# A change to a kernel

A Trainium2 kernel in raw Bass. Each change is traced through the code before it is run; then its result is given, and at the end why.

## The inputs

The reference program's inputs, by name, type and shape:

~~~text
x: float32 [4, 2048, 512]
ctx_1024: float32 [4, 77, 512]
mask_BxS2_bf0: bool [4, 77]
mask_BxS2_bk1: bool [4, 77]
g_xattn: float32 [2]
g_ffn: float32 [2]
L0_xattn_conv_w: float32 [4, 512, 512]
L0_xattn_conv_b: float32 [512]
L0_ffn_weight: float32 [512, 512]
L0_ffn_bias: float32 [512]
L1_xattn_U_w: float32 [512, 512]
L1_xattn_D_param: float32 [1, 512]
L1_ffn_Wr: float32 [512, 8]
L1_ffn_W1: float32 [8, 512, 2048]
L1_ffn_W2: float32 [8, 2048, 512]
~~~

## The kernel

This version passes the check below. Parts that the changes do not touch are left out, as marked.

~~~python
from contextlib import ExitStack
import concourse.bass as bass
from concourse import mybir
F32 = mybir.dt.float32
F32R = mybir.dt.float32r
BF16 = mybir.dt.bfloat16
FP8 = mybir.dt.float8e4
I32 = mybir.dt.int32
U8 = mybir.dt.uint8
ALU = mybir.AluOpType
ACT = mybir.ActivationFunctionType
AX = mybir.AxisListType
P = 128
EPS = 1e-5
def ds(start, size):
    return bass.ds(start, size)
def flamingo_two_layers(nc, x, ctx, kmask, g_xattn, g_ffn, conv_w, conv_b, ffn_w, ffn_b, u_w, d_param,
                        wr, w1, w2, out):
    B, S, D = x.shape
    L = ctx.shape[1]
    E, _, F = w1.shape
    RATE = conv_w.shape[0]
    KB = D // P
    T = 4
    G = T * P
    NG = B * S // G
    NQ = S // G
    N = B * S
    HALF = S // 2
    TC = (L - RATE) // RATE + 1
    CW = TC * RATE
    KEEP_A = HALF - TC
    BLK = 32
    NB = D // BLK
    CAP = int(1.25 * N / E)
    CT = CAP // P
    NC = E * CT
    CH = 2
    CN = CH * P
    FB = F // P
    KC = CAP // CN
    MAXC = E * KC
    RING = 8
    assert NQ == 4 and KB == 4 and B * TC <= P and D == 512 and CAP % CN == 0
    comp_d = nc.dram_tensor("comp_d", [B * TC, D], F32, kind="Internal").ap()
    uq_d = nc.dram_tensor("uq_d", [B, P, 2 * KB * L], F32, kind="Internal").ap()
    cx_d = nc.dram_tensor("cx_d", [B, L, 2 * D], F32, kind="Internal").ap()
    t_d = nc.dram_tensor("t_d", [N + 1, D], F32, kind="Internal").ap()
    x3_d = nc.dram_tensor("x3_d", [N + 1, D], F32, kind="Internal").ap()
    slot_d = nc.dram_tensor("slot_d", [P * NC, 2], F32, kind="Internal").ap()
    xf = x.rearrange("b s d -> (b s) d")
    of = out.rearrange("b s d -> (b s) d")
    top = ExitStack()
    with top:
        def mem(stack):
            return lambda name, shape, dt: stack.enter_context(nc.sbuf_tensor(name, shape, dt))
        def sem(name):
            return top.enter_context(nc.semaphore(name))
        ready = sem("ready")
        settled_at = {e: sem("settled_" + e.name.lower()) for e in (nc.gpsimd.engine, nc.vector.engine, nc.tensor.engine,
                                                                    nc.sync.engine, nc.scalar.engine)}
        def settled(eng):
            eng.sem_inc(settled_at[eng.engine], 1)
        sb = mem(top)
        bank = [top.enter_context(nc.psum_tensor(f"bank{i}", [P, 512], F32)) for i in range(8)]
# ... lines 66 to 79 left out
        mg = tb("mg", [P, NQ * T], F32)
        ng = tb("ng", [P, NQ * T], F32)
# ... lines 82 to 93 left out
        with setup:
# ... lines 95 to 133 left out
            DVE_STEPS = ["zero", "gbias", "kmf", "maskb", "kfree", "anyk", "anyi", "anyr", "gx",
# ... lines 135 to 142 left out
            PE_STEPS = ["anyk", *[f"uw{k}" for k in range(KB)], *[f"cxT{k}" for k in range(KB)],
# ... lines 144 to 146 left out
            ACT_STEPS = [*[f"cxhi{b}" for b in range(B)], "xln", "xrs", *[f"uw{k}" for k in range(KB)],
# ... lines 148 to 153 left out
            POOL_STEPS = 14
            block = setup.enter_context(nc.Block())
            @block.sync
            def _(sp):
# ... lines 158 to 171 left out
                sp.wait_ge(k_dve, dve_at["zero"])
                sp.dma_start(t_d[N:N + 1, :], zrow[:, :]).then_inc(w_init, 16)
                sp.dma_start(x3_d[N:N + 1, :], zrow[:, :]).then_inc(w_init, 16)
                sp.wait_ge(k_pool, POOL_STEPS)
                sp.dma_start(slot_d.rearrange("(p c) w -> p (c w)", p=P),
# ... lines 177 to 192 left out
            def _(pool):
# ... lines 194 to 197 left out
                pool.memset(ones[:, :], 1.0).then_inc(k_pool, 1)
                pool.memset(mg[:, :], 1.0).then_inc(k_pool, 1)
                pool.memset(counts[:, :], 0.0).then_inc(k_pool, 1)
                pool.memset(eps[:, :], EPS).then_inc(k_pool, 1)
# ... lines 202 to 217 left out
            def _(act):
# ... lines 219 to 225 left out
                act.wait_ge(k_dve, dve_at[f"xmv{B - 1}"])
                act.activation(xln[:, :], xmv[:, :, 1], ACT.Ln, bias=eps[0:CW, :]).then_inc(k_act, 1)
                act.wait_ge(k_act, act_at["xln"])
                act.activation(xrs[:, :], xln[:, :], ACT.Exp, scale=-0.5).then_inc(k_act, 1)
                for k in range(KB):
                    act.wait_ge(k_pe, pe_at[f"uw{k}"])
# ... lines 232 to 244 left out
                def transposes(step, pieces):
                    for dst, src in pieces:
                        last = pe.transpose(bank[bank_of[step]][:, dst], src, ident[0:src.shape[0], 0:src.shape[0]])
                    last.then_inc(k_pe, 1)
# ... lines 249 to 289 left out
                def step(name, instruction):
                    instruction.then_inc(k_dve, 1)
                    done[0] += 1
                    assert dve_at[name] == done[0], name
                def after(name):
                    dve.wait_ge(k_dve, dve_at[name])
# ... lines 296 to 328 left out
                step("ng", dve.tensor_scalar(ng[:, :], nmask[:, :], 1.0, gates[:, 0:1], ALU.add, ALU.mult))
                step("mg", dve.tensor_scalar(mg[:, :], nmask[:, :], -1.0, gates[:, 0:1], ALU.mult, ALU.mult))
# ... lines 331 to 364 left out
        X = tb("X", [P, T * T, D], F32)
        xs = tb("xs", [P, T, D], F32)
        n1 = tb("n1", [P, T, D], F32)
        q8 = tb("q8", [P, T, D], FP8)
        xdT_hi = tb("xdT_hi", [P, KB, G], F32R)
        xdT_lo = tb("xdT_lo", [P, KB, G], F32R)
        n2 = tb("n2", [P, T, D], F32)
        n2T_hi = tb("n2T_hi", [P, KB, G], F32R)
        n2T_lo = tb("n2T_lo", [P, KB, G], F32R)
# ... lines 374 to 382 left out
        x3 = tb("x3", [P, 2 * T, D], F32)
        tt = tb("tt", [P, T, D], F32)
        tT = tb("tT", [P, KB, G], F32)
        y = tb("y", [P, T, D], F32)
        def small(name, *shape, dt=F32):
            return tb(name, [P, *shape], dt)
        ln = {}
# ... lines 390 to 392 left out
        a_sc, a_m, y_sc, y_nb = small("a_sc", T), small("a_m", T), small("y_sc", T), small("y_nb", T)
# ... lines 394 to 402 left out
        s_xs, s_x, s_uq, s_cx, s_t, s_x3, s_y, s_slot = (sem("s_" + n) for n in ("xs", "x", "uq", "cx", "t", "x3", "y", "slot"))
        g_x1, g_xb, g_xd = (sem("g_" + n) for n in ("x1", "xb", "xd"))
        a_u, a_n1, a_bh, a_n2, a_ch, a_uh, a_st, a_al, a_th, a_tt, a_tT, a_re, a_y = (
            sem("a_" + n) for n in ("u", "n1", "bh", "n2", "ch", "uh", "st", "al", "th", "tt", "tT", "re", "y"))
        p_bt, p_bm, p_ct, p_cu, p_cs, p_cr, p_ca, p_co, p_dt, p_dl, p_dp = (
            sem("p_" + n) for n in ("bt", "bm", "ct", "cu", "cs", "cr", "ca", "co", "dt", "dl", "dp"))
        v_ln = {k: sem(f"v_ln_{k}") for k in "abcd"}
        a_rs = {k: sem(f"a_rs_{k}") for k in "abcd"}
        v_ab, v_s, v_q, v_bl, v_x2, v_cl, v_ul = (sem("v_" + n) for n in ("ab", "s", "q", "bl", "x2", "cl", "ul"))
        v_sm, v_scf, v_tl, v_x3, v_ys = (sem("v_" + n) for n in ("sm", "scf", "tl", "x3", "ys"))
        v_r, v_oh, v_pp, v_fl, v_pay, v_tok, v_flat = (sem("v_" + n) for n in ("r", "oh", "pp", "fl", "pay", "tok", "flat"))
        LN = 2 * T + 1
        b_bt, b_bm, b_ct, b_cu, b_s, b_co, b_d, b_sm = bank
        l_banks = (b_bm, b_ct)
        n_banks = (b_ct, b_bm)
        u_banks = (b_cu, b_bt)
        q_banks = (b_bt, b_cu)
# ... lines 420 to 422 left out
        def wait(eng, s, value):
            if isinstance(value, int) and value <= 0:
                assert value == 0
                return
            eng.wait_ge(s, value)
        STAGES = 6
        STEPS = NG + STAGES - 1
        def groups(t):
            if not isinstance(t, int):
                return tuple(t - n if n else t for n in range(STAGES))
            return tuple(t - n if 0 <= t - n < NG else None for n in range(STAGES))
        def pipeline(eng, body):
            for t in range(STAGES):
                body(*groups(t))
            with eng.Fori(STAGES, NG) as t:
                body(*groups(t))
            for t in range(NG, STEPS):
                body(*groups(t))
# ... lines 441 to 443 left out
        def _(sp):
            def rows(r0, n):
                return xf[ds(r0, n), :]
            def load_group(b, q):
                g = b * NQ + q
                r = b * S + q * G
                shift = TC if q < 2 else L
                wait(sp, s_xs, 48 * g)
                wait(sp, g_x1, g)
                settled(sp)
                sp.dma_start(xs[:, 0:T - 1, :],
                             rows(r + shift, G - P).rearrange("(j p) d -> p j d", p=P)).then_inc(s_xs, 16)
                m = {1: KEEP_A - (HALF - P), 3: (S - L) - (S - P)}.get(q, P // 2)
                sp.dma_start(xs[0:m, T - 1, :], rows(r + shift + G - P, m)).then_inc(s_xs, 16)
                rest = {1: comp_d[ds(b * TC, TC), :], 3: ctx.rearrange("b l d -> (b l) d")[ds(b * L, L), :]}
                sp.dma_start(xs[m:P, T - 1, :],
                             rest.get(q, None) if q in rest else rows(r + shift + G - P + m, P - m)).then_inc(s_xs, 16)
                wait(sp, s_x, 16 * g)
                settled(sp)
                if not isinstance(g, int) or g >= T:
                    wait(sp, v_x3, T * (g - 3))
                    settled(sp)
                sp.dma_start(X[:, q * T:q * T + T, :], rows(r, G).rearrange("(j p) d -> p j d", p=P)).then_inc(s_x, 16)
            def load_keys(b):
                wait(sp, p_cs, NQ * b)
                settled(sp)
                sp.dma_start(uq[:, :, :, :].bitcast(F32).rearrange("p w k l -> p (w k l)"),
                             uq_d.rearrange("b p c -> (b p) c")[ds(b * P, P), :]).then_inc(s_uq, 16)
            def load_values(b):
                wait(sp, p_co, NQ * b * T)
                settled(sp)
                sp.dma_start(cxb[:, :, :].bitcast(F32).rearrange("l w d -> l (w d)"),
                             cx_d.rearrange("b l c -> (b l) c")[ds(b * L, L), :]).then_inc(s_cx, 16)
            def batch(b):
                load_group(b, 0)
                load_group(b, 1)
                load_group(b, 2)
                load_keys(b)
                load_group(b, 3)
                load_values(b)
            batch(0)
            with sp.Fori(1, B) as b:
                batch(b)
            sp.wait_ge(s_t, 16 * NG)
            sp.wait_ge(s_x3, 16 * NG)
            sp.wait_ge(s_y, 16 * NG)
            sp.wait_ge(s_slot, 16 * T * NG)
        @block.gpsimd
        def _(pool):
            def scatter_slots(g):
                wait(pool, v_flat, g + 1)
                settled(pool)
                for j in range(T):
                    pool.indirect_dma_start(
                        out=slot_d, out_offset=bass.IndirectOffsetOnAxis(ap=flat[:, j:j + 1], axis=0),
                        in_=pay[:, j, :], in_offset=None, bounds_check=P * NC - 1, oob_is_err=False).then_inc(s_slot, 16)
            def body(z, a, b, c, d, e):
                if a is not None:
                    r = (a % T) * T
                    wait(pool, s_x, 16 * (a + 1))
                    wait(pool, a_u, T * (a + 1))
                    settled(pool)
                    pool.tensor_tensor(X[:, ds(r, T), :], X[:, ds(r, T), :], xs[:, :, :], ALU.add).then_inc(g_x1, 1)
                if e is not None and (not isinstance(e, int) or e >= 1):
                    scatter_slots(e - 1)
                if a is not None:
# ... lines 510 to 512 left out
                    pool.tensor_tensor(X[:, ds(r, T), :], X[:, ds(r, T), :],
                                       gbias[:, :].unsqueeze(1).to_broadcast([P, T, D]), ALU.add).then_inc(g_xb, 1)
                    for j in range(T):
                        wait(pool, v_q, T * a + j + 1)
# ... lines 517 to 524 left out
        def _(act):
            def rstd(kind, g):
                _, mv, rs, _ = ln[kind]
                wait(act, v_ln[kind], (LN + 2 * (kind == "a")) * g + 2 * T)
                act.activation(lv[kind][:, :], mv[:, :, 1], ACT.Ln, bias=eps[:, :]).then_inc(a_rs[kind], 1)
                wait(act, a_rs[kind], 2 * g + 1)
                act.activation(rs[:, :], lv[kind][:, :], ACT.Exp, scale=-0.5).then_inc(a_rs[kind], 1)
            def normed(kind, dst, src, s):
                for j in range(T):
                    act.activation(dst[:, j, :], src(j), ACT.Identity, bias=ln[kind][3][:, j:j + 1],
                                   scale=ln[kind][2][:, j:j + 1]).then_inc(s, 1)
            def body(z, a, b, c, d, e):
                def turned_hi(dst, banks, turned, g, s, free, first, end):
                    if g is None:
                        return
                    if first == 0:
                        wait(act, free, KB * g)
                    for j in range(first, end):
                        wait(act, turned, T * g + j + 1)
                        act.activation(dst[:, :, j * P:j * P + P],
                                       banks[j % 2][:, :].rearrange("p (k i) -> p k i", k=KB), ACT.Copy).then_inc(s, 1)
                def up(h):
                    if c is None:
                        return
                    wait(act, p_cu, KB * c + h + 1)
                    if h == 0:
                        wait(act, p_cs, c)
                    act.activation(up_hi[:, h, :], u_banks[h % 2][:, :], ACT.Relu).then_inc(a_uh, 1)
                def turned_input(j):
                    if e is None:
                        return
                    if j == 0:
                        wait(act, p_dl, e)
                    wait(act, p_dt, T * e + j + 1)
                    act.activation(tT[:, :, j * P:j * P + P], b_d[:, :].rearrange("p (k i) -> p k i", k=KB),
                                   ACT.Copy).then_inc(a_tT, 1)
                if e is not None:
                    rstd("d", e)
                    er = e * G
                    xe = (e % 2) * T
                if d is not None:
                    wait(act, v_sm, 4 * d + 2)
                    act.activation(al[:, :, :], sc[:, :, :], ACT.Exp).then_inc(a_al, 1)
                if e is not None:
                    wait(act, v_ln["d"], LN * (e + 1))
                    wait(act, s_t, 16 * e)
                    wait(act, p_dt, T * e)
                    settled(act)
                    normed("d", tt, lambda j: x3[:, ds(xe + j, 1), :], a_tt)
                if d is not None:
                    wait(act, p_ca, d + 1)
                    wait(act, p_co, T * d)
                    act.activation(alT_hi[:, :], b_s[0:L, :], ACT.Copy).then_inc(a_th, 1)
                turned_input(0)
                turned_input(1)
                if a is not None:
                    rstd("b", a)
                    wait(act, v_ln["b"], LN * (a + 1))
                    wait(act, p_bt, T * a)
                    normed("b", n1, lambda j: X[:, ds((a % T) * T + j, 1), :], a_n1)
                turned_input(2)
                turned_input(3)
                up(0)
                if b is not None:
                    rstd("c", b)
                up(1)
                if b is not None:
                    wait(act, v_ln["c"], LN * (b + 1))
                    wait(act, p_ct, T * b)
                    normed("c", n2, lambda j: X[:, ds((b % T) * T + j, 1), :], a_n2)
                if e is not None:
                    wait(act, v_r, 7 * e + 2)
                    act.activation(re_[:, :, :], rd[:, :, :], ACT.Exp).then_inc(a_re, 1)
                    wait(act, a_tt, T * (e + 1))
                    act.dma_start(t_d[ds(er, G), :].rearrange("(j p) e -> p j e", p=P), tt[:, :, :]).then_inc(s_t, 16)
                    act.dma_start(x3_d[ds(er, G), :].rearrange("(j p) e -> p j e", p=P),
                                  x3[:, ds(xe, T), :]).then_inc(s_x3, 16)
                up(2)
                up(3)
                turned_hi(n2T_hi, n_banks, p_ct, b, a_ch, p_cu, 0, 2)
                if e is not None:
                    wait(act, v_ys, 2 * (e + 1))
                    wait(act, s_y, 16 * e)
                    settled(act)
                    for j in range(T):
                        act.activation(y[:, j, :], x3[:, ds(xe + j, 1), :], ACT.Identity, bias=y_nb[:, j:j + 1],
                                       scale=y_sc[:, j:j + 1]).then_inc(a_y, 1)
                    wait(act, a_y, T * (e + 1))
                    act.dma_start(of[ds(er, G), :].rearrange("(j p) e -> p j e", p=P), y[:, :, :]).then_inc(s_y, 16)
                turned_hi(n2T_hi, n_banks, p_ct, b, a_ch, p_cu, 2, T)
                if z is not None:
                    rstd("a", z)
                    wait(act, v_ln["a"], (LN + 2) * (z + 1))
                    for j in range(T):
                        act.activation(xs[:, j, :], xs[:, j, :], ACT.Identity, bias=ln["a"][3][:, j:j + 1],
                                       scale=a_sc[:, j:j + 1]).then_inc(a_u, 1)
                if c is not None:
                    wait(act, p_cs, c + 1)
                    wait(act, p_cr, c)
                    act.activation(sT[:, :], b_s[0:L, :], ACT.Identity, bias=maskb[:, ds(c, 1)]).then_inc(a_st, 1)
                turned_hi(xdT_hi, q_banks, p_bt, a, a_bh, p_bm, 0, T)
            pipeline(act, body)
        @block.tensor
        def _(pe):
            def product(dst, terms):
                for n, (l, r) in enumerate(terms):
                    last = pe.matmul(dst, l, r, start=(n == 0), stop=(n == len(terms) - 1))
                return last
            def split_terms(l_hi, l_lo, r_hi, r_lo):
                return [(l_hi, r_hi), (l_hi, r_lo), (l_lo, r_hi)]
            def turn(dst_bank, src, j):
                for k in range(KB):
                    last = pe.transpose(dst_bank[:, k * P:k * P + P], src[:, j, k * P:k * P + P], ident[:, :])
                return last
            def body(z, a, b, c, d, e):
# ... lines 640 to 646 left out
                def linear(j):
                    if b is None:
                        return
                    if j == 0:
                        wait(pe, v_cl, T * b)
                    wait(pe, v_bl, T * b + j + 1)
                    if j >= 2:
                        wait(pe, v_x2, T * b + j - 1)
# ... lines 655 to 659 left out
                def attend(j):
                    if d is None:
                        return
                    if j == 0:
                        wait(pe, v_tl, d + 1)
                        wait(pe, s_cx, 16 * (d // NQ + 1))
                    wait(pe, v_x3, T * d + j)
                    js = slice(j * P, j * P + P)
                    product(b_co[:, :], split_terms(alT_hi[:, js], alT_lo[:, js], cxb[:, 0, :], cxb[:, 1, :])
                            ).then_inc(p_co, 1)
                def project(h):
                    if c is None:
                        return
                    if h == 0:
                        wait(pe, v_cl, T * (c + 1))
                    if h >= 2:
                        wait(pe, v_ul, KB * c + h - 1)
                    hs = slice(h * P, h * P + P)
                    product(u_banks[h % 2][:, :],
                            [term for k in range(KB) for term in
                             split_terms(uw_hi[:, k, hs], uw_lo[:, k, hs], n2T_hi[:, k, :], n2T_lo[:, k, :])]
                            ).then_inc(p_cu, 1)
                def turn_normed(j):
                    if b is not None:
                        wait(pe, a_n2, T * b + j + 1)
                        if j < 2:
                            wait(pe, v_x2, T * b + 3 + j)
                        else:
                            wait(pe, v_cl, T * b + j - 1)
                        turn(n_banks[j % 2], n2, j).then_inc(p_ct, 1)
                def turn_quantised(j):
                    if a is not None:
                        wait(pe, g_xd, T * a + j + 1)
                        if j < 2:
                            if c is not None:
                                wait(pe, v_ul, KB * c + 3 + j)
                        else:
                            wait(pe, v_bl, T * a + j - 1)
                        turn(q_banks[j % 2], n1, j).then_inc(p_bt, 1)
                def turn_input(j):
                    if e is not None:
                        wait(pe, a_tt, T * e + j + 1)
                        wait(pe, a_tT, T * e + j)
                        turn(b_d, tt, j).then_inc(p_dt, 1)
                linear(0)
                if d is not None:
# ... lines 706 to 759 left out
        def _(dve):
            def moments(kind, g, src):
                st_, mv, _, _ = ln[kind]
                s, per = v_ln[kind], LN + 2 * (kind == "a")
                settled(dve)
                for j in range(T):
                    dve.bn_stats(st_[:, j, :], src(j)).then_inc(s, 1)
                for j in range(T):
                    wait(dve, s, per * g + j + 1)
                    settled(dve)
                    dve.bn_aggr(mv[:, j, :], st_[:, j, :]).then_inc(s, 1)
            def shift(kind, g):
                _, mv, rs, nb = ln[kind]
                wait(dve, a_rs[kind], 2 * (g + 1))
                dve.scalar_tensor_tensor(out=nb[:, :], in0=mv[:, :, 0], scalar=-1.0, in1=rs[:, :],
                                         op0=ALU.mult, op1=ALU.mult).then_inc(v_ln[kind], 1)
            def body(z, a, b, c, d, e):
                def tile_of(g, j):
                    return X[:, ds((g % T) * T + j, 1), :]
                def add_linear(j):
                    if b is None:
                        return
                    if j == 0:
                        wait(dve, g_xb, b + 1)
                    wait(dve, p_bm, T * b + j + 1)
                    xb = tile_of(b, j).rearrange("p o d -> p (o d)")
                    dve.scalar_tensor_tensor(out=xb, in0=l_banks[j % 2][:, :], scalar=gates[:, 2:3], in1=xb,
                                             op0=ALU.mult, op1=ALU.add).then_inc(v_x2, 1)
                def add_attention(j):
                    if d is None:
                        return
                    if j == 0:
                        wait(dve, v_scf, d + 1)
                        if not isinstance(d, int) or d >= 2:
                            wait(dve, s_x3, 16 * (d - 1))
                            wait(dve, a_y, T * (d - 1))
                    wait(dve, p_co, T * d + j + 1)
                    xb = tile_of(d, j).rearrange("p o d -> p (o d)")
                    dve.scalar_tensor_tensor(out=x3[:, ds((d % 2) * T + j, 1), :].rearrange("p o d -> p (o d)"),
                                             in0=b_co[:, :], scalar=scf[:, j:j + 1], in1=xb,
                                             op0=ALU.mult, op1=ALU.add).then_inc(v_x3, 1)
                def up_rest(h):
                    if c is None:
                        return
                    wait(dve, a_uh, KB * c + h + 1)
                    if h == 0:
                        wait(dve, p_cs, c)
                    dve.scalar_tensor_tensor(out=up_lo[:, h, :], in0=u_banks[h % 2][:, :], scalar=0.0,
                                             in1=up_hi[:, h, :].bitcast(F32), op0=ALU.max, op1=ALU.subtract
                                             ).then_inc(v_ul, 1)
                def turned_rest(banks, hi, lo, g, j, ready_hi, s):
                    if g is None:
                        return
                    wait(dve, ready_hi, T * g + j + 1)
                    dve.tensor_tensor(lo[:, :, j * P:j * P + P], banks[j % 2][:, :].rearrange("p (k i) -> p k i", k=KB),
                                      hi[:, :, j * P:j * P + P].bitcast(F32), ALU.subtract).then_inc(s, 1)
# ... lines 816 to 821 left out
                if e is not None:
                    shift("d", e)
                    _, _, rs, nb = ln["d"]
                    wait(dve, v_ln["d"], LN * (e + 1))
                    dve.tensor_scalar(y_sc[:, :], rs[:, :], gates[:, 3:4], 1.0, ALU.mult, ALU.add).then_inc(v_ys, 1)
                    dve.tensor_scalar(y_nb[:, :], nb[:, :], gates[:, 3:4], None, ALU.mult).then_inc(v_ys, 1)
                add_linear(0)
                if d is not None:
                    wait(dve, a_al, d + 1)
                    dve.tensor_reduce(ssm[:, :], al[:, :, :], AX.X, ALU.add).then_inc(v_sm, 1)
                    wait(dve, v_sm, 4 * d + 3)
                    dve.reciprocal(srd[:, :], ssm[:, :]).then_inc(v_sm, 1)
# ... lines 834 to 837 left out
                if a is not None:
                    wait(dve, g_x1, a + 1)
                    moments("b", a, lambda j: tile_of(a, j))
                add_linear(1)
                add_attention(0)
                if a is not None:
                    shift("b", a)
                add_linear(2)
                add_attention(1)
                add_linear(3)
                add_attention(2)
                up_rest(0)
                if b is not None:
                    wait(dve, v_x2, T * (b + 1))
                    moments("c", b, lambda j: tile_of(b, j))
                add_attention(3)
                up_rest(1)
                if e is not None:
                    ce = lambda v: v[:, :].unsqueeze(2).to_broadcast([P, T, E])
                    wait(dve, p_dl, e + 1)
                    dve.tensor_reduce(rmx[:, :], p_lg[:, :, :], AX.X, ALU.max).then_inc(v_r, 1)
                    wait(dve, v_r, 7 * e + 1)
                    dve.tensor_tensor(rd[:, :, :], p_lg[:, :, :], ce(rmx), ALU.subtract).then_inc(v_r, 1)
                    wait(dve, v_r, 7 * e + 2)
                    dve.scalar_tensor_tensor(out=rw[:, :, :], in0=rd[:, :, :], scalar=0.0, in1=rev[:, :, :],
                                             op0=ALU.is_equal, op1=ALU.mult).then_inc(v_r, 1)
                    wait(dve, v_r, 7 * e + 3)
                    dve.tensor_reduce(rwm[:, :], rw[:, :, :], AX.X, ALU.max).then_inc(v_r, 1)
                    wait(dve, v_r, 7 * e + 4)
                    dve.tensor_tensor(oh[:, :, :], rw[:, :, :], ce(rwm), ALU.is_equal).then_inc(v_oh, 1)
                    wait(dve, v_oh, 3 * e)
                    dve.tensor_copy(cntb[:, :], counts[:, :])
                    wait(dve, v_oh, 3 * e + 1)
                    dve.tensor_copy(ohb[:, :, :], oh[:, :, :]).then_inc(v_oh, 1)
                    dve.tensor_reduce(ohs[:, :], oh[:, :, :].rearrange("p j e -> p e j"), AX.X, ALU.add).then_inc(v_r, 1)
                if b is not None:
                    shift("c", b)
                if a is not None:
                    for j in range(T):
                        wait(dve, a_n1, T * a + j + 1)
                        dve.tensor_reduce(ab[:, j, :], n1[:, j, :].rearrange("p (n c) -> p n c", c=BLK), AX.X, ALU.max,
                                          apply_absolute_value=True).then_inc(v_ab, 1)
                    wait(dve, v_ab, T * (a + 1))
                    wait(dve, g_xd, T * a)
                    dve.tensor_scalar(s64[:, :, :], ab[:, :, :], 64 / 7.5, 64e-30, ALU.mult, ALU.max).then_inc(v_s, 1)
                up_rest(2)
                if a is not None:
                    wait(dve, v_s, 2 * a + 1)
                    dve.reciprocal(i64[:, :, :], s64[:, :, :]).then_inc(v_s, 1)
                if a is not None:
                    wait(dve, v_s, 2 * a + 2)
                    settled(dve)
                    for j in range(T):
                        dve.tensor_tensor(q8[:, j, :].rearrange("p (n c) -> p n c", c=BLK),
                                          n1[:, j, :].rearrange("p (n c) -> p n c", c=BLK),
                                          i64[:, j, :].unsqueeze(2).to_broadcast([P, NB, BLK]),
                                          ALU.mult, saturate=False).then_inc(v_q, 1)
                if e is not None:
                    wait(dve, a_re, e + 1)
                    dve.tensor_reduce(rsum[:, :], re_[:, :, :], AX.X, ALU.add).then_inc(v_r, 1)
                    wait(dve, v_r, 7 * e + 5)
                    dve.tensor_tensor(counts[:, :], counts[:, :], ohs[:, :], ALU.add).then_inc(v_oh, 1)
                    wait(dve, v_r, 7 * e + 6)
                    dve.reciprocal(rp[:, :], rsum[:, :]).then_inc(v_r, 1)
                up_rest(3)
                turned_rest(n_banks, n2T_hi, n2T_lo, b, 0, a_ch, v_cl)
                turned_rest(n_banks, n2T_hi, n2T_lo, b, 1, a_ch, v_cl)
                if d is not None:
                    wait(dve, v_x3, T * (d + 1))
                    moments("d", d, lambda j: x3[:, ds((d % 2) * T + j, 1), :])
                if e is not None:
                    wait(dve, p_dp, e + 1)
                    dve.tensor_tensor(rpe[:, :, :], p_pos[:, :, :], oh[:, :, :], ALU.mult).then_inc(v_pp, 1)
                    wait(dve, v_pp, 7 * e + 1)
                    dve.tensor_reduce(pos[:, :], rpe[:, :, :], AX.X, ALU.add).then_inc(v_pp, 1)
                    wait(dve, v_pp, 7 * e + 2)
                    dve.tensor_scalar(over[:, :], pos[:, :], float(CAP), float(1 << 20), ALU.is_gt, ALU.mult).then_inc(v_pp, 1)
                    dve.tensor_scalar(posi[:, :], pos[:, :], -1.0, None, ALU.add).then_inc(v_pp, 1)
                    dve.scalar_tensor_tensor(out=fl1[:, :], in0=rwm[:, :], scalar=-float(CT * P), in1=pos[:, :],
                                             op0=ALU.mult, op1=ALU.add).then_inc(v_pp, 1)
                    wait(dve, v_pp, 7 * e + 5)
                    dve.scalar_tensor_tensor(out=fl2[:, :], in0=fl1[:, :], scalar=1.0 / P, in1=over[:, :],
                                             op0=ALU.mult, op1=ALU.add).then_inc(v_pp, 1)
                    dve.tensor_scalar(posm[:, :], posi[:, :], P - 1, None, ALU.bitwise_and).then_inc(v_pp, 1)
                    wait(dve, v_pp, 7 * e + 7)
                    dve.scalar_tensor_tensor(out=fl1[:, :], in0=posm[:, :], scalar=NC - 1.0 / P, in1=fl2[:, :],
                                             op0=ALU.mult, op1=ALU.add).then_inc(v_fl, 1)
                    wait(dve, v_fl, e + 1)
                    wait(dve, s_slot, 16 * T * e)
                    wait(dve, v_r, 7 * e + 7)
                    wait(dve, v_tok, e)
                    dve.tensor_scalar(pay[:, :, 1], rp[:, :], gates[:, 3:4], None, ALU.mult).then_inc(v_pay, 1)
                    dve.tensor_copy(pay[:, :, 0].bitcast(I32), tokid[:, :]).then_inc(v_pay, 1)
                    dve.tensor_scalar(flat[:, :], fl1[:, :], float(E * CT) - 1.0 / P, None, ALU.add).then_inc(v_flat, 1)
                    wait(dve, v_pay, 2 * e + 2)
                    dve.tensor_scalar(tokid[:, :], tokid[:, :], float(G), None, ALU.add).then_inc(v_tok, 1)
                if z is not None:
                    wait(dve, s_xs, 48 * (z + 1))
                    moments("a", z, lambda j: xs[:, j, :])
                turned_rest(n_banks, n2T_hi, n2T_lo, b, 2, a_ch, v_cl)
                turned_rest(n_banks, n2T_hi, n2T_lo, b, 3, a_ch, v_cl)
                if z is not None:
                    _, mv, rs, nb = ln["a"]
                    s, at = v_ln["a"], (LN + 2) * z + 2 * T
                    rz = (z % T) * T
                    wait(dve, a_rs["a"], 2 * (z + 1))
                    dve.tensor_tensor(a_m[:, :], rs[:, :], mg[:, ds(rz, T)], ALU.mult).then_inc(s, 1)
                    wait(dve, s, at + 1)
                    dve.tensor_tensor(a_sc[:, :], a_m[:, :], ng[:, ds(rz, T)], ALU.add).then_inc(s, 1)
                    dve.scalar_tensor_tensor(out=nb[:, :], in0=mv[:, :, 0], scalar=-1.0, in1=a_m[:, :],
                                             op0=ALU.mult, op1=ALU.mult).then_inc(s, 1)
                turned_rest(q_banks, xdT_hi, xdT_lo, a, 0, a_bh, v_bl)
                turned_rest(q_banks, xdT_hi, xdT_lo, a, 1, a_bh, v_bl)
                turned_rest(q_banks, xdT_hi, xdT_lo, a, 2, a_bh, v_bl)
                turned_rest(q_banks, xdT_hi, xdT_lo, a, 3, a_bh, v_bl)
            pipeline(dve, body)
        token_block.close()
        plan = ExitStack()
        with plan:
            pt = mem(plan)
            CI = MAXC + 8
            onesc = pt("onesc", [P, P], F32)
            tot = pt("tot", [1, E], F32)
            more = pt("more", [1, KC - 1, E], F32)
# ... lines 962 to 972 left out
            def _(pool):
                pool.iota(cidx[:, :], [[1, CI]], base=0, channel_multiplier=0,
                          allow_small_or_imprecise_dtypes=True).then_inc(c_io, 1)
            @block.tensor
            def _(pe):
                pe.wait_ge(c_one, 1)
                pe.matmul(bank[0][:, 0:E], onesc[:, :], counts[:, :], start=True, stop=True).then_inc(c_tot, 1)
# ... lines 980 to 982 left out
                def chain(instruction):
                    instruction.then_inc(c_v, 1)
                    n[0] += 1
                    dve.wait_ge(c_v, n[0])
# ... lines 987 to 1016 left out
        with exp:
# ... lines 1018 to 1044 left out
            def w1_block(f):
                return stage[:, f % RING, 0, :].rearrange("p (k c) -> p k c", k=KB)
            def w2_block(f):
                return stage[:, f % RING, 1, :]
            def load(eng, ap, top_value):
                return nc.values_load(ap, engines=[eng.engine], min_val=0, max_val=top_value)
# ... lines 1051 to 1057 left out
                def load_weights(e):
                    for f in range(FB):
                        s = f % RING
                        wait(sp, e_split[s], e * (2 * FB // RING) + 2 * (f // RING))
                        settled(sp)
                        sp.dma_start(stage[:, s, 0, :].rearrange("p (k c) -> p k c", k=KB),
                                     w1v[ds(e * KB, KB), :, f * P:f * P + P].rearrange("k p c -> p k c")
                                     ).then_inc(e_w[s], 16)
                        sp.dma_start(stage[:, s, 1, :], w2v[ds(e * F + f * P, P), :]).then_inc(e_w[s], 16)
# ... lines 1067 to 1070 left out
            def _(pool):
                def gather(dst, table, idx, s):
                    for i in range(CH):
                        pool.indirect_dma_start(out=dst[:, i, :], out_offset=None, in_=table,
                                                in_offset=bass.IndirectOffsetOnAxis(ap=idx[:, i:i + 1], axis=0),
                                                bounds_check=N, oob_is_err=False).then_inc(s, 16)
                def scatter():
                    for i in range(CH):
                        pool.indirect_dma_start(out=of, out_offset=bass.IndirectOffsetOnAxis(ap=idx_x[:, i:i + 1], axis=0),
                                                in_=ob[:, i, :], in_offset=None, bounds_check=N - 1,
                                                oob_is_err=False).then_inc(e_sc, 16)
                def split_w1(e):
                    for f in range(FB):
                        pool.wait_ge(e_hi, e * (2 * FB) + 2 * f + 1)
                        settled(pool)
                        fs = slice(f * P, f * P + P)
                        pool.tensor_tensor(w1_lo[:, :, fs], w1_block(f), w1_hi[:, :, fs].bitcast(F32),
                                           ALU.subtract).then_inc(e_split[f % RING], 1)
                def chunk(c):
# ... lines 1090 to 1094 left out
                    at = load(pool, chunk_col[:, ds(c, 1)], NC - CH)
                    pool.tensor_copy(idx_x[:, :], slots[:, ds(at, CH), 0].bitcast(I32)).then_inc(e_ix, 1)
                    pool.tensor_copy(gp[:, :], slots[:, ds(at, CH), 1]).then_inc(e_ix, 1)
                    pool.wait_ge(e_ix, (c + 1) * 2)
                    settled(pool)
# ... lines 1100 to 1134 left out
                def inputs(c):
                    act.wait_ge(e_T, c + 1)
                    if not isinstance(c, int):
                        act.wait_ge(e_m1, c * FB)
                    for i in range(CH):
                        act.activation(inT_hi[:, :, i * P:i * P + P], tbk[i][:, :].rearrange("p (k c) -> p k c", k=KB),
                                       ACT.Copy).then_inc(e_ih, 1)
                def split_high(e, f, last):
                    s = f % RING
                    act.wait_ge(e_w[s], e * (32 * (FB // RING)) + 32 * (f // RING + 1))
                    if last is not None:
                        act.wait_ge(e_m2, last * FB + f + 1)
                    act.activation(w1_hi[:, :, f * P:f * P + P], w1_block(f), ACT.Copy).then_inc(e_hi, 1)
                    act.activation(w2_hi[:, f, :], w2_block(f), ACT.Copy).then_inc(e_hi, 1)
                def chunk(c, following):
                    for f in range(FB):
                        act.wait_ge(e_m1, c * FB + f + 1)
                        if f >= 2:
                            act.wait_ge(e_m2, c * FB + f - 1)
                        act.activation(hT_hi[:, f % 2, :], hb[f % 4][:, 0:CN], ACT.Relu).then_inc(e_hh, 1)
                        if following is not None and f >= 2:
                            split_high(following, f - 2, c)
                    inputs(c + 1)
                    if following is not None:
                        for f in range(FB - 2, FB):
                            split_high(following, f, c)
# ... lines 1161 to 1176 left out
                def turn(c):
                    pe.wait_ge(e_gt, (c + 1) * (16 * CH))
                    for i in range(CH):
                        for k in range(KB):
                            last = pe.transpose(tbk[i][:, k * P:k * P + P], tg[:, i, k * P:k * P + P], ident[:, :])
                    last.then_inc(e_T, 1)
                def first_product(f):
                    fs = slice(f * P, f * P + P)
                    n = 0
                    for k in range(KB):
                        for l, r in ((w1_hi, inT_hi), (w1_hi, inT_lo), (w1_lo, inT_hi)):
                            last = pe.matmul(hb[f % 4][:, 0:CN], l[:, k, fs], r[:, k, :], start=(n == 0), stop=(n == 3 * KB - 1))
                            n += 1
                    last.then_inc(e_m1, 1)
                def second_product(f):
                    for i in range(CH):
                        js = slice(i * P, i * P + P)
                        for n, (l, r) in enumerate(((hT_hi, w2_hi), (hT_hi, w2_lo), (hT_lo, w2_hi))):
                            last = pe.matmul(acc[i][:, :], l[:, f % 2, js], r[:, f, :], start=(f == 0 and n == 0),
                                             stop=(f == FB - 1 and n == 2))
                    last.then_inc(e_m2, 1)
# ... lines 1198 to 1214 left out
            def _(dve):
                def inputs(c):
                    for i in range(CH):
                        dve.wait_ge(e_ih, c * CH + i + 1)
                        dve.tensor_tensor(inT_lo[:, :, i * P:i * P + P], tbk[i][:, :].rearrange("p (k c) -> p k c", k=KB),
                                          inT_hi[:, :, i * P:i * P + P].bitcast(F32), ALU.subtract).then_inc(e_il, 1)
                def split_w2(e, f):
                    dve.wait_ge(e_hi, e * (2 * FB) + 2 * f + 2)
                    dve.tensor_tensor(w2_lo[:, f, :], w2_block(f), w2_hi[:, f, :].bitcast(F32),
                                      ALU.subtract).then_inc(e_split[f % RING], 1)
                LAG = 3
# ... lines 1226 to 1260 left out
_INS = ["x", "ctx_1024", "mask_BxS2_bk1", "g_xattn", "g_ffn", "L0_xattn_conv_w", "L0_xattn_conv_b",
        "L0_ffn_weight", "L0_ffn_bias", "L1_xattn_U_w", "L1_xattn_D_param", "L1_ffn_Wr", "L1_ffn_W1", "L1_ffn_W2"]
def kernel(**inputs):
# ... lines 1264 to 1269 left out
    for name in _INS:
        a = _np.ascontiguousarray(inputs[name])
        arrays[f"in_{name}_dram"] = a
        args.append(nc.dram_tensor(f"in_{name}_dram", a.shape, _mybir.dt.from_np(a.dtype), kind="ExternalInput").ap())
    shape = tuple(inputs["x"].shape)
    args.append(nc.dram_tensor("out_0_dram", shape, _mybir.dt.float32, kind="ExternalOutput").ap())
# ... lines 1276 to 1279 left out
~~~

## The check

Each version is built for the chip and then run in the instruction-level simulator with its race detector on. The run must end, and the outputs must be finite and agree with the reference within bounds. A version can fail by a data race, a semaphore race, a deadlock, NaN or inf, wrong values, a read of memory that it has not written, or a refusal by the build. The simulator fills memory that was never written with NaN and refuses most reads of bytes that still belong to an earlier tile. The race detector takes semaphore waits and drains, with what follows from them, as order. Queue order serves between TensorE's matmuls and transposes, except in the row-tile case below; on another engine it does not order a compute instruction's write after an earlier compute instruction's read, whatever the distance. It also counts as data races, when nothing orders them, two engines on one PSUM bank and 32-partition quadrant, reads included; two matmuls from different row tiles of one tiling mode into one bank and quadrant; and two Pool instructions in which different Q7 cores both read or both write the same 16 partitions, the cores being counted from each operand's start partition. A wait on an engine's compute instruction covers its earlier compute instructions. Most reads of SBUF or PSUM bytes last written under another tensor's name are refused, padding included.

## Change 1, to the kernel above

~~~diff
--- before.py
+++ after.py
@@ -582,9 +582,32 @@
                     wait(act, v_ln["b"], LN * (a + 1))
                     wait(act, p_bt, T * a)
                     normed("b", n1, lambda j: X[:, ds((a % T) * T + j, 1), :], a_n1)
+                if e is not None:
+                    wait(act, a_tt, T * (e + 1))
+                    act.dma_start(t_d[ds(er, G), :].rearrange("(j p) e -> p j e", p=P), tt[:, :, :]).then_inc(s_t, 16)
+                    if d is not None:
+                        wait(act, v_x3, T * d + 1)
+                    act.dma_start(x3_d[ds(er, G), :].rearrange("(j p) e -> p j e", p=P),
+                                  x3[:, ds(xe, T), :]).then_inc(s_x3, 16)
+                if e is not None:
+                    wait(act, v_ys, 2 * (e + 1))
+                    wait(act, s_y, 16 * e)
+                    settled(act)
+                    for j in range(T):
+                        act.activation(y[:, j, :], x3[:, ds(xe + j, 1), :], ACT.Identity, bias=y_nb[:, j:j + 1],
+                                       scale=y_sc[:, j:j + 1]).then_inc(a_y, 1)
+                    wait(act, a_y, T * (e + 1))
+                    act.dma_start(of[ds(er, G), :].rearrange("(j p) e -> p j e", p=P), y[:, :, :]).then_inc(s_y, 16)
                 turned_input(2)
                 turned_input(3)
+                if z is not None:
+                    rstd("a", z)
                 up(0)
+                if z is not None:
+                    wait(act, v_ln["a"], (LN + 2) * (z + 1))
+                    for j in range(T):
+                        act.activation(xs[:, j, :], xs[:, j, :], ACT.Identity, bias=ln["a"][3][:, j:j + 1],
+                                       scale=a_sc[:, j:j + 1]).then_inc(a_u, 1)
                 if b is not None:
                     rstd("c", b)
                 up(1)
@@ -595,29 +618,10 @@
                 if e is not None:
                     wait(act, v_r, 7 * e + 2)
                     act.activation(re_[:, :, :], rd[:, :, :], ACT.Exp).then_inc(a_re, 1)
-                    wait(act, a_tt, T * (e + 1))
-                    act.dma_start(t_d[ds(er, G), :].rearrange("(j p) e -> p j e", p=P), tt[:, :, :]).then_inc(s_t, 16)
-                    act.dma_start(x3_d[ds(er, G), :].rearrange("(j p) e -> p j e", p=P),
-                                  x3[:, ds(xe, T), :]).then_inc(s_x3, 16)
                 up(2)
+                turned_hi(n2T_hi, n_banks, p_ct, b, a_ch, p_cu, 0, 2)
                 up(3)
-                turned_hi(n2T_hi, n_banks, p_ct, b, a_ch, p_cu, 0, 2)
-                if e is not None:
-                    wait(act, v_ys, 2 * (e + 1))
-                    wait(act, s_y, 16 * e)
-                    settled(act)
-                    for j in range(T):
-                        act.activation(y[:, j, :], x3[:, ds(xe + j, 1), :], ACT.Identity, bias=y_nb[:, j:j + 1],
-                                       scale=y_sc[:, j:j + 1]).then_inc(a_y, 1)
-                    wait(act, a_y, T * (e + 1))
-                    act.dma_start(of[ds(er, G), :].rearrange("(j p) e -> p j e", p=P), y[:, :, :]).then_inc(s_y, 16)
                 turned_hi(n2T_hi, n_banks, p_ct, b, a_ch, p_cu, 2, T)
-                if z is not None:
-                    rstd("a", z)
-                    wait(act, v_ln["a"], (LN + 2) * (z + 1))
-                    for j in range(T):
-                        act.activation(xs[:, j, :], xs[:, j, :], ACT.Identity, bias=ln["a"][3][:, j:j + 1],
-                                       scale=a_sc[:, j:j + 1]).then_inc(a_u, 1)
                 if c is not None:
                     wait(act, p_cs, c + 1)
                     wait(act, p_cr, c)
@@ -846,12 +850,27 @@
                 add_attention(1)
                 add_linear(3)
                 add_attention(2)
+                if z is not None:
+                    wait(dve, s_xs, 48 * (z + 1))
+                    moments("a", z, lambda j: xs[:, j, :])
                 up_rest(0)
+                if z is not None:
+                    _, mv, rs, nb = ln["a"]
+                    s, at = v_ln["a"], (LN + 2) * z + 2 * T
+                    rz = (z % T) * T
+                    wait(dve, a_rs["a"], 2 * (z + 1))
+                    dve.tensor_tensor(a_m[:, :], rs[:, :], mg[:, ds(rz, T)], ALU.mult).then_inc(s, 1)
+                    wait(dve, s, at + 1)
+                    dve.tensor_tensor(a_sc[:, :], a_m[:, :], ng[:, ds(rz, T)], ALU.add).then_inc(s, 1)
+                    dve.scalar_tensor_tensor(out=nb[:, :], in0=mv[:, :, 0], scalar=-1.0, in1=a_m[:, :],
+                                             op0=ALU.mult, op1=ALU.mult).then_inc(s, 1)
                 if b is not None:
                     wait(dve, v_x2, T * (b + 1))
                     moments("c", b, lambda j: tile_of(b, j))
                 add_attention(3)
                 up_rest(1)
+                if b is not None:
+                    shift("c", b)
                 if e is not None:
                     ce = lambda v: v[:, :].unsqueeze(2).to_broadcast([P, T, E])
                     wait(dve, p_dl, e + 1)
@@ -870,8 +889,6 @@
                     wait(dve, v_oh, 3 * e + 1)
                     dve.tensor_copy(ohb[:, :, :], oh[:, :, :]).then_inc(v_oh, 1)
                     dve.tensor_reduce(ohs[:, :], oh[:, :, :].rearrange("p j e -> p e j"), AX.X, ALU.add).then_inc(v_r, 1)
-                if b is not None:
-                    shift("c", b)
                 if a is not None:
                     for j in range(T):
                         wait(dve, a_n1, T * a + j + 1)
@@ -884,6 +901,9 @@
                 if a is not None:
                     wait(dve, v_s, 2 * a + 1)
                     dve.reciprocal(i64[:, :, :], s64[:, :, :]).then_inc(v_s, 1)
+                turned_rest(n_banks, n2T_hi, n2T_lo, b, 0, a_ch, v_cl)
+                turned_rest(n_banks, n2T_hi, n2T_lo, b, 1, a_ch, v_cl)
+                up_rest(3)
                 if a is not None:
                     wait(dve, v_s, 2 * a + 2)
                     settled(dve)
@@ -899,17 +919,21 @@
                     dve.tensor_tensor(counts[:, :], counts[:, :], ohs[:, :], ALU.add).then_inc(v_oh, 1)
                     wait(dve, v_r, 7 * e + 6)
                     dve.reciprocal(rp[:, :], rsum[:, :]).then_inc(v_r, 1)
-                up_rest(3)
-                turned_rest(n_banks, n2T_hi, n2T_lo, b, 0, a_ch, v_cl)
-                turned_rest(n_banks, n2T_hi, n2T_lo, b, 1, a_ch, v_cl)
-                if d is not None:
-                    wait(dve, v_x3, T * (d + 1))
-                    moments("d", d, lambda j: x3[:, ds((d % 2) * T + j, 1), :])
+                turned_rest(n_banks, n2T_hi, n2T_lo, b, 2, a_ch, v_cl)
+                turned_rest(n_banks, n2T_hi, n2T_lo, b, 3, a_ch, v_cl)
                 if e is not None:
                     wait(dve, p_dp, e + 1)
                     dve.tensor_tensor(rpe[:, :, :], p_pos[:, :, :], oh[:, :, :], ALU.mult).then_inc(v_pp, 1)
                     wait(dve, v_pp, 7 * e + 1)
                     dve.tensor_reduce(pos[:, :], rpe[:, :, :], AX.X, ALU.add).then_inc(v_pp, 1)
+                if d is not None:
+                    wait(dve, v_x3, T * (d + 1))
+                    moments("d", d, lambda j: x3[:, ds((d % 2) * T + j, 1), :])
+                turned_rest(q_banks, xdT_hi, xdT_lo, a, 0, a_bh, v_bl)
+                turned_rest(q_banks, xdT_hi, xdT_lo, a, 1, a_bh, v_bl)
+                turned_rest(q_banks, xdT_hi, xdT_lo, a, 2, a_bh, v_bl)
+                turned_rest(q_banks, xdT_hi, xdT_lo, a, 3, a_bh, v_bl)
+                if e is not None:
                     wait(dve, v_pp, 7 * e + 2)
                     dve.tensor_scalar(over[:, :], pos[:, :], float(CAP), float(1 << 20), ALU.is_gt, ALU.mult).then_inc(v_pp, 1)
                     dve.tensor_scalar(posi[:, :], pos[:, :], -1.0, None, ALU.add).then_inc(v_pp, 1)
@@ -931,25 +955,6 @@
                     dve.tensor_scalar(flat[:, :], fl1[:, :], float(E * CT) - 1.0 / P, None, ALU.add).then_inc(v_flat, 1)
                     wait(dve, v_pay, 2 * e + 2)
                     dve.tensor_scalar(tokid[:, :], tokid[:, :], float(G), None, ALU.add).then_inc(v_tok, 1)
-                if z is not None:
-                    wait(dve, s_xs, 48 * (z + 1))
-                    moments("a", z, lambda j: xs[:, j, :])
-                turned_rest(n_banks, n2T_hi, n2T_lo, b, 2, a_ch, v_cl)
-                turned_rest(n_banks, n2T_hi, n2T_lo, b, 3, a_ch, v_cl)
-                if z is not None:
-                    _, mv, rs, nb = ln["a"]
-                    s, at = v_ln["a"], (LN + 2) * z + 2 * T
-                    rz = (z % T) * T
-                    wait(dve, a_rs["a"], 2 * (z + 1))
-                    dve.tensor_tensor(a_m[:, :], rs[:, :], mg[:, ds(rz, T)], ALU.mult).then_inc(s, 1)
-                    wait(dve, s, at + 1)
-                    dve.tensor_tensor(a_sc[:, :], a_m[:, :], ng[:, ds(rz, T)], ALU.add).then_inc(s, 1)
-                    dve.scalar_tensor_tensor(out=nb[:, :], in0=mv[:, :, 0], scalar=-1.0, in1=a_m[:, :],
-                                             op0=ALU.mult, op1=ALU.mult).then_inc(s, 1)
-                turned_rest(q_banks, xdT_hi, xdT_lo, a, 0, a_bh, v_bl)
-                turned_rest(q_banks, xdT_hi, xdT_lo, a, 1, a_bh, v_bl)
-                turned_rest(q_banks, xdT_hi, xdT_lo, a, 2, a_bh, v_bl)
-                turned_rest(q_banks, xdT_hi, xdT_lo, a, 3, a_bh, v_bl)
             pipeline(dve, body)
         token_block.close()
         plan = ExitStack()
~~~

### Trace

1. Hunks, in the diff's order.
   - ACT, after `normed("b")`: the t_d and x3_d stores move here with a new `wait(act, v_x3, T * d + 1)`. The y block follows (v_ys, s_y, a_y).
   - ACT, around `up(0)`: `rstd("a")` goes before it, the xs normalisation (v_ln a, a_u) after it.
   - ACT, late: `turned_hi(..., 0, 2)` goes before `up(3)`, and the old places are deleted.
   - DVE: moments a goes before `up_rest(0)`, its tail (a_m, a_sc, nb) after it, and `shift("c")` after `up_rest(1)`.
   - DVE: n2 rests 0 and 1 and `up_rest(3)` go before q8. Rests 2 and 3 go before `p_dp`, moments d after `pos`, and the q rests before `over`.

2. Can the earlier x3 store spoil DVE's `wait(dve, s_x3, 16 * (d - 1))`? At t=6, d=2 and e=1. DVE wants 16, from group 0, while ACT's store of group 1 raises the semaphore towards 32. ACT first waits for v_x3 >= 9. DVE makes that increment after its s_x3 wait, so the two are ordered. At t=5, d=1 has no s_x3 wait. At t=NG+4, d is None and DVE makes no such wait. This is closed by the new v_x3 line.

3. Does that v_x3 wait close a cycle through `turned_input(2)`? `normed("b")` already needs v_ln b at LN*(a+1), which includes `shift("b")`. DVE issues that after `add_attention(0)`, in both orders. The old ACT therefore passed `add_attention(0)` before `turned_input(2)` too. In the drain steps from t = NG + 1 a is None, but the PE body keeps its order, so `attend(0)` does not sit behind `turn_input(3)` there. No cycle.

4. Reuse of x3, tt and y. Group e+2 overwrites x3's slot only after s_x3 16*(e+1) and a_y T*(e+1). The a_y wait also covers the earlier ACT reads of that slot. tt's next write waits for s_t and p_dt, and y's for s_y. DVE rewrites y_sc after `shift("d")` has waited for the next a_rs d, which follows the y activations on ACT. All ordered.

5. Counts for a: LN=9, so there are 11 increments per group. For z=0, moments reach 8, `rstd` waits 8, the tail waits 9, and ACT waits 11. For z=5, these are 63, 63, 64 and 66. `bn_aggr` waits 11z+j+1, so the previous tail has finished reading mv and a_m. The tail's a_rs wait also covers ACT's previous reads of nb and a_sc. The values agree.

6. Can moments a wait for itself through s_xs? The load of group z needs `g_x1` at z, from Pool's add of group a at the head of its body, fed by a_u from the previous step. SP's preceding X load needs v_x3 T*(z-4), also previous work. At z=4, load_values(0) waits for nothing; for b=1 it needs p_co 16, from d=3 at step 7, before z=8. Available in time.

7. ACT `rstd("a")` before `up(0)` needs DVE through `add_attention(2)`. The old `up_rest(0)` also followed that, so `attend(2)` cannot need this step's v_ul. DVE's `up_rest(0)` then gets a_uh, and the tail releases ACT. `shift("c")` needs `rstd("c")`, issued before `up(1)`. No cycle.

8. Does `turned_hi` before `up(3)` lock? It needs p_cu 4b, meaning `project(3)` of c=b-1, which needs only `up_rest(1)`. It also needs p_ct, from `turn_normed(0)` and `turn_normed(1)`. A PE scores product placed ahead of them and waiting for `up_rest(3)` would lock. That part of the PE body is left out, so this remains a risk, not a finding. The printed `turn_normed` waits only for a_n2, v_x2 and v_cl.

9. Banks: `turned_hi` reads b_ct and b_bm, and `up(3)` reads b_bt, so their exchange overlaps no bank. DVE's rests follow a_ch, and `turn_normed(2)` follows v_cl. `turn_quantised(0)` writes b_bt after v_ul 4c+3, which alone does not cover `up_rest(3)`. But g_xd needs v_q, and q8 now follows `up_rest(3)`, whose a_uh wait covers ACT's read. If anything this order is stronger.

10. The router split keeps the order of v_pp, v_r and v_oh increments. n2 rests 2 and 3 do not need p_dp. The q rests before the slot arithmetic need only a_bh. Pool's next scatter waits for v_flat, and DVE's s_slot 64e comes from this step's earlier scatters. These orders close.

11. Forecast: no printed line gives a race or a miscount. The riskiest new access is the early x3 store, closed by the v_x3 wait. The residual risk is a deadlock from the unseen PE order around scores and `turn_normed`. A pass is the likelier result.

Verdict before the run: it passes the check (chance of passing: 68 in 100).

### Result

The version passed the check.

## Why change 1 passed

A near version failed with a semaphore race:

~~~text
SemaphoreRace: Activation (I-1677) increments semaphore 127:s_x3 from 192 to 208 and is not ordered after DVE (I-5029)'s wait for it >= 192, which can be met by Activation (I-1597) (incremented it to 192) and also by this update: on hardware the wait may pass after either.
~~~

From that version to this one (the hunks that bear on the fault; 5 others are left out):

~~~diff
--- before.py
+++ after.py
@@ -586,4 +586,6 @@
                     wait(act, a_tt, T * (e + 1))
                     act.dma_start(t_d[ds(er, G), :].rearrange("(j p) e -> p j e", p=P), tt[:, :, :]).then_inc(s_t, 16)
+                    if d is not None:
+                        wait(act, v_x3, T * d + 1)
                     act.dma_start(x3_d[ds(er, G), :].rearrange("(j p) e -> p j e", p=P),
                                   x3[:, ds(xe, T), :]).then_inc(s_x3, 16)
~~~

The place that could break most easily is the early x3 store. The message names DVE's wait for `s_x3` >= 192 and ACT's increment from 192 to 208. `16 * (d - 1)` gives d = 13. The increment belongs to e = 12. Both are step t = 17.

While a group `a` exists, ACT is already ordered. `normed("b")` waits for `v_ln["b"]` at `LN * (a + 1)`, which `shift("b")` completes on DVE after `add_attention(0)`, where the `s_x3` wait stands. The groups number NG = NQ * B, a multiple of 4. At t = 17 with d = 13, a missing `a` needs 14 <= NG <= 16, hence 16. That makes t = 17 the first drain step without `a`, so the near version likely lost its order there.

The added `wait(act, v_x3, T * d + 1)` asks for 53, the increment of `add_attention(0)` for d = 13. DVE issues it after its `s_x3` wait. In the kernel before the change, `wait(act, v_r, 7 * e + 2)` stood before the store, and DVE makes that increment after `add_attention(3)`.

The deciding rule comes from the message: an update that could also meet a wait must be ordered after it, or after the increments that the wait counted.

On a chip. No chip run of this version is shown, and a pass in the simulator leaves that open.

The trace in hindsight. Step 2 decided it, naming the added `v_x3` wait as the line that orders the store after DVE's wait. Its trip at t = 6 has a = 5, where `v_ln["b"]` already orders the two; the line matters from t = NG + 1, where `a` is None, a trip the trace did not run for this race. Steps 7 and 8 lean on left-out PE order, and step 9 on Pool's left-out `g_xd` increments. The pass settles, for the simulated run, step 8's doubt that scores ahead of `turn_normed` might lock.

To carry over. When a store that increments a semaphore moves earlier in a software pipeline, check that it stays ordered after every other engine's wait for the previous value, or after the increments which that wait counted, and run the drain steps, where a stage that supplied the order is absent.
